# Start-up modulation vectors: the shift row of the first layer norm is projected, copied, transposed and stored in four 128-column pieces

A Trainium2 kernel in raw Bass, reviewed for correctness before it was run.

## The reference

~~~python
import numpy as np
import jax
import jax.numpy as jnp
def _softmax(x, axis=-1):
    return jax.nn.softmax(x, axis=axis)
def _gelu(x):
    return jax.nn.gelu(x, approximate=True)
def _silu(x):
    return jax.nn.silu(x)
def _sigmoid(x):
    return jax.nn.sigmoid(x)
def _layernorm(x, axis=-1, eps=1e-05):
    m = jnp.mean(x, axis=axis, keepdims=True)
    v = jnp.var(x, axis=axis, keepdims=True)
    return (x - m) / jnp.sqrt(v + eps)
def _scatter_add(tgt, idx, src, axis=0):
    return tgt.at[idx].add(src)
def _segment_sum(src, seg, n):
    return jax.ops.segment_sum(src, seg, n)
kernel_name = 'mk_adaln_d1_jaxref_r4_805883'
def setup_inputs(seed: int=0):
    np.random.seed(seed)
    _w = jnp.asarray
    def _L0_attn_setup():
        import jax, jax.numpy as jnp
        from jax import lax
        import numpy as np
        D_MODEL, D_STATE, D_CONV, DT_RANK = (512, 16, 4, 128)
        B, L = (2, 256)
        key = jax.random.key(seed)
        ks = jax.random.split(key, 6)
        return {'x': jax.random.normal(ks[0], (B, L, D_MODEL), dtype=jnp.float32), 'conv_w': jax.random.normal(ks[1], (D_MODEL, 1, D_CONV), dtype=jnp.float32) * 0.2, 'conv_b': jnp.zeros((D_MODEL,), dtype=jnp.float32), 'xproj_w': jax.random.normal(ks[2], (DT_RANK + 2 * D_STATE, D_MODEL), dtype=jnp.float32) * 0.02, 'dtproj_w': jax.random.normal(ks[3], (D_MODEL, DT_RANK), dtype=jnp.float32) * 0.05, 'dtproj_b': jnp.zeros((D_MODEL,), dtype=jnp.float32), 'A_log': jnp.zeros((D_MODEL, D_STATE), dtype=jnp.float32), 'D_skip': jnp.ones((D_MODEL,), dtype=jnp.float32)}
    _L0_attn_in = _L0_attn_setup()
    def _L0_ffn_setup():
        import jax, jax.numpy as jnp
        import numpy as np
        D = 512
        H_TOTAL = 2048
        E = 8
        K = 2
        HE = H_TOTAL // E
        B, S = (2, 512)
        key = jax.random.key(seed)
        ks = jax.random.split(key, 8)
        scale_up = 1.0 / np.sqrt(D)
        scale_dn = 1.0 / np.sqrt(HE)
        return {'x': jax.random.normal(ks[0], (B, S, D), dtype=jnp.float32), 'Wg1': jax.random.normal(ks[1], (E, D), dtype=jnp.float32) * 0.02, 'Wg2': jax.random.normal(ks[2], (E, E), dtype=jnp.float32) * 0.2, 'Wup': jax.random.uniform(ks[3], (E, HE, D), dtype=jnp.float32, minval=-scale_up, maxval=scale_up), 'bup': jax.random.uniform(ks[4], (E, HE), dtype=jnp.float32, minval=-scale_up, maxval=scale_up), 'Wdown': jax.random.uniform(ks[5], (E, D, HE), dtype=jnp.float32, minval=-scale_dn, maxval=scale_dn), 'bdown': jax.random.uniform(ks[6], (E, D), dtype=jnp.float32, minval=-scale_dn, maxval=scale_dn)}
    _L0_ffn_in = _L0_ffn_setup()
    _L0_c = _w((lambda *s: np.random.randn(*s).astype(np.float32) * 0.05)(4, 512))
    _L0_wmod = _w((lambda *s: np.random.randn(*s).astype(np.float32) * 0.05)(512, 6 * 512) * 512 ** (-0.5))
    _d = {'L0_attn_x': _L0_attn_in['x'], 'L0_attn_conv_w': _L0_attn_in['conv_w'], 'L0_attn_conv_b': _L0_attn_in['conv_b'], 'L0_attn_xproj_w': _L0_attn_in['xproj_w'], 'L0_attn_dtproj_w': _L0_attn_in['dtproj_w'], 'L0_attn_dtproj_b': _L0_attn_in['dtproj_b'], 'L0_attn_A_log': _L0_attn_in['A_log'], 'L0_attn_D_skip': _L0_attn_in['D_skip'], 'L0_ffn_Wg1': _L0_ffn_in['Wg1'], 'L0_ffn_Wg2': _L0_ffn_in['Wg2'], 'L0_ffn_Wup': _L0_ffn_in['Wup'], 'L0_ffn_bup': _L0_ffn_in['bup'], 'L0_ffn_Wdown': _L0_ffn_in['Wdown'], 'L0_ffn_bdown': _L0_ffn_in['bdown'], 'L0_c': _L0_c, 'L0_wmod': _L0_wmod}
    _x0 = _d['L0_attn_x']
    _d['L0_attn_x'] = jax.random.normal(jax.random.fold_in(jax.random.key(seed), 1), (4, 1024, 512), dtype=_x0.dtype)
    del _x0
    return _d
def reference(L0_attn_x, L0_attn_conv_w, L0_attn_conv_b, L0_attn_xproj_w, L0_attn_dtproj_w, L0_attn_dtproj_b, L0_attn_A_log, L0_attn_D_skip, L0_ffn_Wg1, L0_ffn_Wg2, L0_ffn_Wup, L0_ffn_bup, L0_ffn_Wdown, L0_ffn_bdown, L0_c, L0_wmod):
    def _L0_attn_ref(x, conv_w, conv_b, xproj_w, dtproj_w, dtproj_b, A_log, D_skip):
        import jax, jax.numpy as jnp
        from jax import lax
        import numpy as np
        D_MODEL, D_STATE, D_CONV, DT_RANK = (512, 16, 4, 128)
        B, L = (2, 256)
        b, l, d = x.shape
        k = conv_w.shape[-1]
        n = A_log.shape[-1]
        r = dtproj_w.shape[-1]
        xt = jnp.transpose(x, (0, 2, 1))
        xp = jnp.pad(xt, ((0, 0), (0, 0), (k - 1, 0)))
        u = lax.conv_general_dilated(xp, conv_w, window_strides=(1,), padding='VALID', feature_group_count=d) + conv_b[None, :, None]
        u_bld = jnp.transpose(u, (0, 2, 1))
        x_dbl = jnp.einsum('bld,ed->ble', u_bld, xproj_w)
        dt = x_dbl[..., :r]
        Bm = x_dbl[..., r:r + n]
        Cm = x_dbl[..., r + n:]
        delta = jax.nn.softplus(jnp.einsum('blr,dr->bld', dt, dtproj_w) + dtproj_b)
        A = -jnp.exp(A_log)
        deltaA = jnp.exp(delta[..., None] * A)
        deltaBu = delta[..., None] * Bm[:, :, None, :] * u_bld[..., None]
        def step(h, inp):
            dA, dBu, c = inp
            h = dA * h + dBu
            y = jnp.einsum('bdn,bn->bd', h, c)
            return (h, y)
        h0 = jnp.zeros((b, d, n), dtype=x.dtype)
        _, ys = lax.scan(step, h0, (jnp.transpose(deltaA, (1, 0, 2, 3)), jnp.transpose(deltaBu, (1, 0, 2, 3)), jnp.transpose(Cm, (1, 0, 2))))
        y = jnp.transpose(ys, (1, 0, 2)) + u_bld * D_skip
        return y
    def _L0_ffn_ref(x, Wg1, Wg2, Wup, bup, Wdown, bdown):
        import jax, jax.numpy as jnp
        import numpy as np
        D = 512
        H_TOTAL = 2048
        E = 8
        K = 2
        HE = H_TOTAL // E
        B, S = (2, 512)
        Bd, Sd, Dd = x.shape
        T = Bd * Sd
        xt = x.reshape(T, Dd)
        logits = jnp.tanh(xt @ Wg1.T) @ Wg2.T
        _, top_idx = jax.lax.top_k(logits, K)
        top_logits = jnp.take_along_axis(logits, top_idx, axis=1)
        top_scores = jax.nn.softmax(top_logits.astype(jnp.float32), axis=1).astype(logits.dtype)
        rows = jnp.arange(T)[:, None]
        scores = jnp.zeros_like(logits).at[rows, top_idx].set(top_scores)
        up = jnp.einsum('td,ehd->teh', xt, Wup) + bup
        h = jax.nn.silu(up)
        down = jnp.einsum('teh,eoh->teo', h, Wdown) + bdown
        out = jnp.einsum('te,teo->to', scores, down)
        return out.reshape(Bd, Sd, Dd)
    x = L0_attn_x
    mod = (_silu(L0_c) @ L0_wmod).reshape(L0_c.shape[0], 6, 1, -1)
    sa, ca, ga, sb, cb, gb = (mod[:, 0], mod[:, 1], mod[:, 2], mod[:, 3], mod[:, 4], mod[:, 5])
    ga = (2 * (ga >= 0) - 1) * jnp.maximum(jnp.abs(ga), 0.25)
    gb = (2 * (gb >= 0) - 1) * jnp.maximum(jnp.abs(gb), 0.25)
    h = _layernorm(x, axis=-1) * (1 + ca) + sa
    x = x + ga * _L0_attn_ref(h, L0_attn_conv_w, L0_attn_conv_b, L0_attn_xproj_w, L0_attn_dtproj_w, L0_attn_dtproj_b, L0_attn_A_log, L0_attn_D_skip)
    h = _layernorm(x, axis=-1) * (1 + cb) + sb
    x = x + gb * _L0_ffn_ref(h, L0_ffn_Wg1, L0_ffn_Wg2, L0_ffn_Wup, L0_ffn_bup, L0_ffn_Wdown, L0_ffn_bdown)
    return x
_drawn_inputs = setup_inputs
def setup_inputs(seed=0):
    import zlib
    import numpy as np
    out = dict(_drawn_inputs(seed))
    spreads = {'L0_attn_conv_b': (0.0, 0.294),
     'L0_attn_dtproj_b': (0.0, 0.8),
     'L0_attn_A_log': (0.0, 0.8),
     'L0_attn_D_skip': (1.0, 0.6)}
    factors = {'L0_attn_xproj_w': 4.319,
     'L0_attn_dtproj_w': 8.0,
     'L0_ffn_bup': 64.0,
     'L0_ffn_bdown': 8.0,
     'L0_ffn_Wup': 3.995,
     'L0_ffn_Wdown': 3.672}
    for name, (base, spread) in spreads.items():
        noise = np.random.default_rng([zlib.crc32(name.encode()), seed]).standard_normal(out[name].shape)
        drawn = base * np.exp(spread * noise) if base else spread * noise
        out[name] = jnp.asarray(drawn.astype(out[name].dtype))
    for name, factor in factors.items():
        out[name] = (out[name] * factor).astype(out[name].dtype)
    return out
~~~

## The kernel before

This version passed the check below.

Parts that the change does not touch are left out, as marked.

~~~python
import concourse.bass as bass
from concourse import mybir
from contextlib import ExitStack
from collections import Counter
T, D, NS, NC = 4096, 512, 16, 8
CT, FT = 512, 256
NE, NM = 8, 16
NF = 2 * NC
W = 4 * NS
NDA, NDB, NG = 2, 4, 3
NH, NWD = 3, 3
SPLIT = {NC - 1}
LAG = 6
F0 = 24
EMPTIED = {"rows": ("rcp", "rcp"), "rowz": ("rcq", "rcq"), "rt": ("mod", "mod"), "gbrows": ("gbcp", "gb0"), "tr": ("hm", "hm"),
           "bcp": ("bct", "bct"), "ct": ("ctm", "ctm"), "dtp": ("dtt", "dtt"), "dz": ("m", "m"),
           "ftr": ("fev", "fev"), "r1": ("r12", "tg"), "r2": ("r22", "lg"), "r5": ("r52", "stt"),
           "flip": ("acc", "acc"), "cpe": ("u3", "u3"), "skx": ("skc", "skc"), "gbt": ("gbm", "gbm"), "gbb": ("gbe", "gbe")}
ATTENTION = {
    "ldx": -6, "sta": (2, 2, 4, 6), "nma": 9, "stb": (11, 12, 14, 20), "rsa": 23, "pad": 39,
    "xn": (26, 27, 28, 31), "tr": (31, 33, 38, 38), "hm": (33, 36, 40, 40), "u3": (36, 37, 46, 46), "hc": 49,
    "ldxp": 41, "lddt": 83, "bcp": 59, "bcq": (59, 61, 64), "bct": 66, "bw": 76, "ct": 67, "ctm": 68, "dtp": 71,
# ... lines 23 to 25 left out
TAPS = [(40, 0, 2, None), (42, 0, 1, 40), (44, 1, 2, None), (46, 2, 2, None), (49, 0, 0, 46), (53, 3, 2, None),
# ... lines 27 to 35 left out
HEAD_TAPS = ((0, 2), (0, 1), (0, 0), (1, 2), (1, 1), (1, 0), (2, 2), (2, 1), (3, 2), (2, 0), (3, 1), (3, 0))
CONV_PE1 = ((2, (45, 47, 50, 51), 53), (3, (51, 55, 57, 59), 61))
SKIP_PE = {0: ((0, 3, 6, 11), (1, 4, 8, 14), (2, 4, 9, 11), (3, 9, 12, 14))}
ROUTER = {
# ... lines 40 to 59 left out
PAIR = {"sr": 0, "wd": 1, "up": (0, 2), "th": (4, 4), "ys": (6, 6), "t1": (4, 6), "g": (7, 9), "dn": (12, 14),
        "to": (18, 18), "fin": (21, 26), "out": (20, 28), "gbl": 22, "xa": 29}
FAST = {"sr": -5, "wd": -3, "up": (0, 2), "th": (3, 3), "ys": (4, 4), "t1": (3, 3), "g": (4, 6), "dn": (10, 13),
        "to": (14, 14), "fin": (19, 27), "out": (35, 35), "gbl": 21, "xa": 21}
TAIL = {"sr": -9, "wd": -11, "up": (-2, -1), "th": (3, 3), "ys": (6, 7), "t1": (4, 5), "g": (7, 7), "dn": (1, 14),
        "to": (16, 19), "fin": (18, 21), "out": (12, 29), "gbl": -4, "xa": 37}
PAIRS = [49, 56, 64, 73, 81, 89, 97, 107, 113, 120, 128, 137, 146, 153, 162, 170]
FAST_PAIRS = [51, 58, 64, 70, 76, 82, 87, 92, 99, 106, 111, 116, 123, 131, 142, 156]
TAIL_PAIRS = [71, 85, 100, 109, 120, 134, 138, 144, 150, 156, 165, 180, 185, 195, 202, 211]
SPLIT_FROM = (13, 3)
LOW = {"wh": (5, 5), "wl": 8, "gh": (9, 10), "gl": (9, 12), "dn": (18, 18)}
SPARE_FROM = (14, 4)
FIRST = ((4, ("gbt",)), (4, ("gbm",)), (8, ("gbb",)), (10, ("gbe",)), (11, ("rowz", 4)),
# ... lines 73 to 77 left out
SKIP = ((2, 10), (3, 12), (0, 14), (1, 14))
WARM = {"begin": 32, "proj": 4, "slot": 4}
# ... lines 80 to 132 left out
    if parts:
        at += [(b + h, ("wh", cs, p, i)) for i, h in enumerate(LOW["wh"])] + [(b + LOW["wl"], ("wl", cs, p))]
        at += [(b + h, (what, cs, 2 * p + i)) for what in ("gh", "gl") for i, h in enumerate(LOW[what])]
    for i, h in enumerate((LOW if parts else pair)["dn"]):
        at += [(b + h, ("dn", cs, 2 * p + i, 0)), (b + h, ("dn", cs, 2 * p + i, 1))]
    if p == NE - 1:
        for what in ("to", "fin", "out"):
            at += [(b + h, (what, cs, j)) for j, h in enumerate(pair[what])]
        if odd and c % 2 and c < NC - 1:
            at.append((b + pair["gbl"], ("gbl", c // 2 + 1)))
        if c + 2 + odd < NC:
            at.append((b + pair["xa"], ("xa", c + 2 + odd, odd)))
    return at
def head():
    a = [("begin",), ("warm", -1, WARM["begin"]), ("diag",)] + [("sta", 0, j) for j in range(4)] + [("rsa", 0)] + [("xn", 0, j) for j in range(4)]
    a += [("pad", 0), ("rows", 1), ("rcp", 1), ("rows", 0), ("rcp", 0), ("tr", 0, 0), ("rt", 1), ("mod", 1)]
    a += [("rt", 0), ("mod", 0)] + [("tr", 0, dt) for dt in (1, 2, 3)]
    for dt in range(4):
        a += [("hm", 0, dt)]
        a += [("cpe", 0, dt)] + [("cpq", 0, dt, tap) for tap in (1, 2, 3)] if dt in pe_tiles(0) else [("u3", 0, dt)]
    a += [("u3", 0, dt) for dt in sorted(pe_tiles(0))]
    a += [("hc", 0), ("ldxp", 0), ("ldb",), ("rows", 2)] + [("conv", 0, dt, tap) for dt, tap in HEAD_TAPS]
    a += [("decay",), ("warm", -2, WARM["proj"])]
    a += [("lddt", 0), ("rcp", 2), ("bcp", 0), ("dtp", 0)]
    a += [(what, 0, kk) for kk in (1, 2, 3) for what in ("bcq", "dtq")] + [("rt", 2), ("mod", 2)]
    a += [("bct", 0), ("dtt", 0), ("bw", 0), ("br", 0, 0), ("br", 0, 1), ("ct", 0), ("ctm", 0)]
    for dt in range(4):
        a += [("dz", 0, dt), ("ab", 0, dt), ("m", 0, dt), ("ex", 0, dt)]
    a += [("gbrows",), ("ldx", 1), ("wu", 0), ("wu", 1), ("bdz",), ("ldc",), ("ln", 0)]
    a += [("del", 0, 0), ("du", 0, 0), ("da", 0, 0, 0), ("gbcp",), ("dbu", 0, 0, 0), ("del", 0, 1), ("du", 0, 1), ("dbu", 0, 0, 1)]
    return a
def schedule():
# ... lines 165 to 228 left out
def adaln_kernel(nc, x, pvec, alog, ct, wmod, xpT, dtT, wg1T, wg2T, wupT, bup, wdT, bdn, out):
    f32, f32r, u32 = mybir.dt.float32, mybir.dt.float32r, mybir.dt.uint32
    ALU, ACT = mybir.AluOpType, mybir.ActivationFunctionType
    EPS = 1e-5
    ctx = ExitStack()
    with ctx:
        def sb(name, shape, dt=f32):
            return ctx.enter_context(nc.sbuf_tensor(name, shape, dt))
        ACC = sb("ACC", [128, 10, D])
        at_u = nc.sbuf_base
        U = sb("U", [128, 4, CT])
        at_delp = nc.sbuf_base
        DELP = sb("DELP", [128, 2, 4, CT + 3])
        DEL = DELP[:, :, :, 3:CT + 3]
        at_du = nc.sbuf_base
        DU = sb("DU", [128, 2, 4, CT])
        BR = sb("BR", [128, 2, CT])
        DB = sb("DB", [128, NDB, CT])
        H = sb("H", [128, NH, 4, CT])
        G = sb("G", [128, NG, FT])
        TY = sb("TY", [128, 4 * FT])
        XT = sb("XT", [128, 4 * D])
        XH = XT[:, 0:4 * FT]
        TO = XT[:, 4 * FT:4 * D].rearrange("p (j d) -> p j d", j=2)
        TH = TY[:, 0:2 * FT].rearrange("p (s t) -> p s t", s=2)
        YS = TY[:, 2 * FT:4 * FT].rearrange("p (s t) -> p s t", s=2)
        SR = sb("SR", [128, 2, FT])
        H2H = sb("H2H", [128, 2, 4, FT], f32r)
        H2L = sb("H2L", [128, 2, 4, FT], f32r)
        WUH = sb("WUH", [128, 4, 2048], f32r)
        WUL = sb("WUL", [128, 4, 2048], f32r)
        WD = sb("WD", [128, NWD, 2, D])
        GB = sb("GB", [128, D])
        PV = sb("PV", [128, 4, 7])
        BUP = sb("BUP", [128, NM])
        BUPH = sb("BUPH", [128, NM])
        AN = sb("AN", [128, 4, NS])
        MOD = sb("MOD", [128, 5, 4, 4])
        DGA = sb("DGA", [128, 4, 4])
        WG1 = sb("WG1", [128, 4, NE])
        WG2 = sb("WG2", [NE, NE])
        BDN = sb("BDN", [96, D], f32r)
        ID = sb("ID", [128, 128])
        ONE = sb("ONE", [128, 1])
        MH = sb("MH", [128, 4])
        IO = sb("IO", [128, 104])
        CTM = sb("CTM", [128, 2, 4, NS])
        ST = sb("ST", [128, NS, 4])
        HC = sb("HC", [128, 4, 3])
        ABS, AMV, ARS, ANM = [sb(f"NA{i}", [128, 4, k]) for i, k in enumerate((6, 2, 1, 1))]
        ASM, ANG, ASQ = [sb(f"NB{i}", [128, 4]) for i in range(3)]
        FSM, FNG, FSQ = [sb(f"NG{i}", [128, 2]) for i in range(3)]
        FRS, FNM = [sb(f"NF{i}", [128, 2, 1]) for i in range(2)]
        JUNK = sb("JUNK", [128, 3, D])
        GBC = sb("GBC", [128, 2, 16])
        LG = sb("LG", [128, 2, NE])
        MX = sb("MX", [128, 2, NE])
        IX = sb("IX", [128, 2, NE], u32)
        IXF = sb("IXF", [128, 2, NE])
        RS = sb("RS", [128, 4, 2])
# ... lines 289 to 291 left out
        SHI = sb("SHI", [128, 2, NE], f32r)
        STT = sb("STT", [104, FT])
        STR = sb("STR", [96, FT], f32r)
        XN2 = XH.rearrange("p (j d) -> p j d", j=2)
        H2F = XH.rearrange("p (j d t) -> p d j t", j=2, d=4)
        HHV, HLV = [[z[:, h].rearrange("p d (j t) -> p d j t", j=2) for h in range(2)] for z in (H2H, H2L)]
        WS = [XH, TY[:]]
        TG, SCT, BDX = STT[0:NE], STT[96:96 + NE], XT[0:96, 4 * FT:4 * FT + D]
        banks = [ctx.enter_context(nc.psum_tensor(f"pb{i}", [128, 512], f32)) for i in range(8)]
        DA, DN = banks[0:2], banks[6:8]
        bscr = nc.dram_tensor("bscr", [NC, NS, CT], f32).ap()
        sscr = nc.dram_tensor("sscr", [2 * NC, NE, FT], f32).ap()
        gscr = nc.dram_tensor("gscr", [4, D], f32).ap()
# ... lines 305 to 308 left out
        CTX = H[:, 1, 3, 0:16].rearrange("p (k b) -> p k b", k=4)
        SC = ST[:, 12:16]
        MT1, MT2 = H[:, 1, 3, 32:48], H[:, 1, 3, 48:64]
        WD0 = WD[:, 0:2].rearrange("p r k d -> p (r k) d")
        WM = [WD0, H[:, 2], XT[:].rearrange("p (k d) -> p k d", k=4), WD0, DEL[:, 1], DU[:, 1]]
        WDH = nc.alloc_sbuf_tensor_at("WDH", [128, 2, 2, D], f32r, offset=at_du)
        WDL = nc.alloc_sbuf_tensor_at("WDL", [128, 2, 2, D], f32r, offset=at_u)
        GHL = nc.alloc_sbuf_tensor_at("GHL", [128, 2, 4, FT], f32r, offset=at_delp)
        GR0, GR1 = ACC[0:4, 8], ACC[0:4, 9]
        RW = [ACC[0:4, i] for i in (2, 3, 6, 7, 2)]
        DGX = [z.rearrange("p s (k m) -> p (s k) m", k=2) for z in (SR[:], G[:, 0:2])]
        order = schedule()
        nth, tally = {}, Counter()
        for task in order:
            tally[task[0]] += 1
            nth[task] = tally[task[0]]
        at = {task: i for i, task in enumerate(order)}
        bank_of, freed = {}, {}
        held, last = {b: None for b in range(2, 8)}, {b: -1 for b in range(2, 8)}
        for task in order:
            what, *k = task
            if what in EMPTIED:
                early = at[EMPTIED[what][0], *k] < at["scan", 1, 0, 0]
                b = min(range(2, 7) if early else range(2, 5), key=lambda b: last[b])
                bank_of[task], freed[task] = b, held[b]
                held[b] = (EMPTIED[what][0], *k)
                last[b] = at[held[b]]
        S = {}
        for name in ("id0", "id", "wrm", "one", "mh", "io", "sc0", "sc", "an0", "an", "buph", "modp", "rcp", "rcq", "rtp", "mod",
                     "clamp", "dga", "gbp", "gb0", "gbt", "gbm", "gbclamp", "gbb", "gbe", "diag", "cpe", "skp", "skc", "whi", "wlo", "bs", "mv", "rs", "xn", "pad", "tr", "hm",
                     "u3", "hc", "conv", "cvs", "cva", "bcp", "bct", "ct", "ctm", "dtp", "dtt", "dz", "ab", "m", "ex", "ln", "del",
                     "du", "ud", "ug", "da", "dbu", "scan", "st", "flip", "acc", "asm", "ang", "asq", "fsm", "fng", "fsq", "frs", "fxn", "ftr", "fev",
                     "hh", "hl", "g1", "tg", "g2", "lg", "rt", "sel", "bdz", "bdh", "bdl", "e1", "p0", "ixf", "r5", "stt", "up", "th", "ys", "t1", "g", "bm",
                     "dn0", "dn1", "to", "fin",
                     "wh", "wl", "gh", "gl", "d_ctx", "d_x", "d_pv", "d_alog", "d_wm0", "d_wmh", "d_xh", "d_wm1", "d_wm2", "d_wm3", "d_wm4", "d_wm5", "d_wg1",
                     "d_wg2", "d_bup", "d_bdn", "d_xa0", "d_xa1", "d_xp", "d_dtp", "d_bw", "d_br0", "d_br1", "d_gs",
                     "d_gb", "d_wu0", "d_wu1", "d_wd0", "d_wd1", "d_wd2", "d_sw", "d_sr0", "d_sr1", "d_o0",
                     "d_o1", "d_o2", "d_o3"):
            S[name] = ctx.enter_context(nc.semaphore(f"s_{name}"))
        def work_bank(eng, task):
            past = freed[task]
            if past is not None:
                sem = next(sem for done, sem in EMPTIED.values() if done == past[0])
                eng.wait_ge(S[sem], nth[past] * (2 if sem in ("fev", "stt") else 1))
# ... lines 353 to 359 left out
        def diag_of(dt):
            return DGX[dt - 2]
        def rows_done(g):
            return 1 + [t[1] for t in order if t[0] == "rows" or (t[0] == "rowy" and t[2] == 3)].index(g)
        def tap_done(eng, c, dt, tap):
# ... lines 365 to 371 left out
        def up_free(eng, i):
            if in_spare(i) and not in_spare(i - 2):
                eng.wait_ge(S["scan"], max(nth["scan", NC - 1, NS - 1, r] for r in range(4)))
                return
            before = i - 2 if in_spare(i) or in_spare(i - 1) else i - 1
# ... lines 377 to 402 left out
        def select(eng, what, cs):
            if what == "sel1":
                if cs == 0:
                    eng.wait_ge(S["io"], 5)
                else:
                    eng.wait_ge(S["r5"], cs)
                eng.wait_ge(S["ixf"], cs + 1)
                eng.wait_ge(S["rt"], 6 * cs + 5)
                for j in range(2):
                    eng.tensor_scalar(S1[:, j], IO[:], IXF[:, j, 0:1], P1[:, j:j + 1], ALU.is_equal,
                                      ALU.mult).then_inc(S["sel"], 1)
            else:
                eng.wait_ge(S["rt"], 6 * cs + 6)
                for j in range(2):
                    eng.tensor_scalar(S2[:, j], IO[:], IXF[:, j, 1:2], P2[:, j:j + 1], ALU.is_equal,
# ... lines 418 to 426 left out
        def _(eng):
            for task in order:
                what, *k = task
                if what == "begin":
# ... lines 431 to 433 left out
                    eng.dma_start(PV[:], pvec).then_inc(S["d_pv"], 16)
                    eng.dma_start(WM[1], wm_v[1]).then_inc(S["d_wm1"], 16)
                    eng.dma_start(WM[0][:, 0:2], wm_v[0][:, 0:2]).then_inc(S["d_wm0"], 16)
                    eng.dma_start(WM[0][:, 2:4], wm_v[0][:, 2:4]).then_inc(S["d_wmh"], 16)
                    eng.wait_ge(S["d_wmh"], 16)
                    eng.dma_start(AN[:], alog).then_inc(S["d_alog"], 16)
                    eng.dma_start(WM[2], wm_v[2]).then_inc(S["d_wm2"], 16)
                elif what == "ldb":
                    eng.dma_start(WM[5], wm_v[5]).then_inc(S["d_wm5"], 16)
                    eng.dma_start(ACC[:, 0:2], x_v[0][:, 0:2]).then_inc(S["d_xa0"], 16)
                    eng.dma_start(ACC[:, 4:6], x_v[0][:, 2:4]).then_inc(S["d_xa1"], 16)
                elif what == "ldc":
                    eng.dma_start(WM[4], wm_v[4]).then_inc(S["d_wm4"], 16)
                    eng.wait_ge(S["modp"], rows_done(0))
                    eng.dma_start(WM[3], wm_v[3]).then_inc(S["d_wm3"], 16)
                    eng.dma_start(WG1[:], wg1T.rearrange("(k p) e -> p k e", p=128)).then_inc(S["d_wg1"], 16)
                    eng.dma_start(WG2[:], wg2T).then_inc(S["d_wg2"], 16)
# ... lines 451 to 461 left out
                elif what == "ldxp":
                    eng.wait_ge(S["tr"], nth["tr", k[0], 3])
                    eng.dma_start(xp_of(k[0]), xpT.rearrange("(k p) e -> p k e", p=128)).then_inc(S["d_xp"], 16)
                elif what == "lddt":
# ... lines 466 to 492 left out
                elif what == "xa":
# ... lines 494 to 497 left out
                    if c == 1:
                        eng.wait_ge(S["rtp"], 5)
                    if c >= 2 + h:
                        eng.wait_ge(S[f"d_o{2 * h}"], 16 * (c - 2 - h + 1))
# ... lines 502 to 555 left out
        def _(eng):
            for task in order:
# ... lines 558 to 589 left out
                elif what == "bdz":
                    eng.wait_ge(S["modp"], rows_done(2))
                    eng.memset(BDX, 0.0).then_inc(S["bdz"], 1)
                elif what == "nma":
# ... lines 594 to 598 left out
                elif what == "pad":
                    c = k[0]
                    if c == 1:
                        eng.wait_ge(S["modp"], rows_done(4))
                    if c >= 2:
                        eng.wait_ge(S["da"], slot(c - 2, NS - 1, 3) + 1)
                    if c % 2:
                        eng.wait_ge(S["hc"], c // 2 + 1)
                        eng.tensor_copy(hm_of(c)[:, :, 0:3], HC[:]).then_inc(S["pad"], 1)
                    else:
                        eng.memset(hm_of(c)[:, :, 0:3], 0.0).then_inc(S["pad"], 1)
                elif what == "cva":
                    c, dt, tap = k
# ... lines 612 to 614 left out
                elif what == "hc" and k[0] % 2 == 0:
                    c = k[0]
                    eng.wait_ge(S["hm"], nth["hm", c, 3])
                    if c > 1:
                        eng.wait_ge(S["pad"], c)
                    eng.tensor_copy(HC[:], hm_of(c)[:, :, 512:515]).then_inc(S["hc"], 1)
                elif what == "del" and k[0]:
# ... lines 622 to 649 left out
                elif what == "r4":
                    cs = k[0]
                    eng.wait_ge(S["rt"], 6 * cs + 4)
                    eng.tensor_copy(IXF[:], IX[:]).then_inc(S["ixf"], 1)
                elif what in ("sel1", "sel2") and k[0] < NF - 2:
# ... lines 655 to 696 left out
        def _(eng):
# ... lines 698 to 704 left out
            for task in order:
                what, *k = task
                if what == "begin":
                    eng.wait_ge(S["d_ctx"], 16)
                    eng.activation(SC, CTX, ACT.Tanh, scale=0.5).then_inc(S["sc0"], 1)
                    eng.wait_ge(S["id"], 1)
                    for x in range(2):
                        eng.activation(H2H[:, 0, 0, x * 128:x * 128 + 128], ID[:], ACT.Copy).then_inc(S["wrm"], 1)
                elif what == "decay":
                    eng.wait_ge(S["d_alog"], 16)
                    eng.activation(AN[:], AN[:], ACT.Exp).then_inc(S["an0"], 1)
                elif what == "diag":
                    eng.wait_ge(S["d_pv"], 16)
                    eng.wait_ge(S["id"], 1)
                    for dt in sorted(pe_tiles(1)):
                        for tap in range(4):
                            t = eng.activation(diag_of(dt)[:, tap], ID[:], ACT.Copy, scale=par(dt, tap))
                    t.then_inc(S["diag"], 1)
                elif what == "skc":
                    c, j = k
                    eng.wait_ge(S["skp"], nth["skp", c, j])
                    eng.activation(acc_tile(c, j), banks[bank_of["skx", c, j]][:], ACT.Copy).then_inc(S["skc"], 1)
                elif what == "gbe":
                    eng.wait_ge(S["gbb"], 1)
                    eng.activation(GR1, banks[bank_of["gbb",]][0:4, :], ACT.Copy).then_inc(S["gbe"], 1)
                elif what == "rcq":
                    g = k[0]
                    eng.wait_ge(S["modp"], rows_done(g))
                    if g == 4:
                        eng.wait_ge(S["rtp"], nth["rt", 0])
                    eng.activation(RW[g], banks[bank_of["rowz", g]][0:4, :], ACT.Copy).then_inc(S["rcq"], 1)
                elif what == "gbcp":
                    eng.wait_ge(S["gbp"], 1)
                    eng.activation(GR0, banks[bank_of["gbrows",]][0:4, :], ACT.Copy).then_inc(S["gb0"], 1)
                elif what == "sta" and k[0]:
                    c, j = k
# ... lines 741 to 752 left out
                    eng.activation(acc_tile(c, jj), acc_tile(c, jj), ACT.Copy, accum_out=FSM[:, j:j + 1]).then_inc(
                        S["fsm"], 1)
                elif what == "fsu":
                    cs, j = k
                    eng.wait_ge(S["fng"], cs + 1)
                    eng.activation(square_out(eng, "fsq"), acc_tile(cs // 2, 2 * (cs % 2) + j), ACT.Square,
                                   bias=FNG[:, j:j + 1], accum_out=FSQ[:, j:j + 1]).then_inc(S["fsq"], 1)
                elif what == "xn":
                    c, j = k
                    if j == 0:
                        eng.wait_ge(S["rs"], 3 * c + 4)
                    eng.activation(xn_of(c)[:, j], xn_of(c)[:, j], ACT.Identity, scale=ARS[:, j],
                                   bias=ANM[:, j]).then_inc(S["xn"], 1)
                elif what == "hm":
                    c, dt = k
                    if c == 0 and dt == 0:
                        eng.wait_ge(S["mod"], max(nth["mod", 0], nth["mod", 1]))
                        eng.wait_ge(S["d_pv"], 16)
                    if c == 1 and dt == 0:
                        eng.wait_ge(S["modp"], rows_done(4))
                    eng.wait_ge(S["tr"], nth["tr", c, dt])
                    eng.activation(hm_of(c)[:, dt, 3:515], banks[bank_of["tr", c, dt]][:], ACT.Identity,
                                   scale=shift(1, dt, c), bias=shift(0, dt, c)).then_inc(S["hm"], 1)
                elif what == "u3":
                    c, dt = k
                    if c > 0 and nth[task] == 4 * c + 1:
                        eng.wait_ge(*skip_done(c - 1))
                    if dt in pe_tiles(c):
                        eng.wait_ge(S["cpe"], nth["cpe", c, dt])
                        eng.activation(U[:, dt], banks[bank_of["cpe", c, dt]][:], ACT.Identity,
                                       bias=par(dt, 4)).then_inc(S["u3"], 1)
                        continue
# ... lines 785 to 787 left out
                elif what == "cvs":
                    c, dt, tap = k
                    i = nth[task]
                    if i == upto("cvs", c - 1) + 1:
                        eng.wait_ge(S["tr"], nth["tr", c, 3])
                    eng.wait_ge(S["pad"], c + 1)
                    if i > 2:
                        eng.wait_ge(S["cva"], i - 2)
                    eng.activation(xn_of(c)[:, 2 + i % 2], hm_of(c)[:, dt, tap:tap + 512], ACT.Copy,
                                   scale=par(dt, tap)).then_inc(S["cvs"], 1)
                elif what == "bct":
                    c = k[0]
                    eng.wait_ge(S["bcp"], c + 1)
                    eng.activation(bct_of(c), banks[bank_of["bcp", c]][0:32, :], ACT.Copy).then_inc(S["bct"], 1)
                elif what == "ctm":
                    c = k[0]
# ... lines 804 to 809 left out
                elif what == "dtt":
                    c = k[0]
                    eng.wait_ge(S["dtp"], c + 1)
                    eng.activation(dtt_of(c), banks[bank_of["dtp", c]][:], ACT.Copy).then_inc(S["dtt"], 1)
                elif what == "ab":
                    c, dt = k
# ... lines 816 to 818 left out
                    eng.wait_ge(S["dz"], nth["dz", c, dt])
                    eng.activation(xn_of(c)[:, dt], banks[bank_of["dz", c, dt]][:], ACT.Abs, bias=par(dt, 5)).then_inc(
                        S["ab"], 1)
                elif what == "m" and k[0]:
                    c, dt = k
                    if dt == 0 and c % 2 == 0:
                        eng.wait_ge(S["hc"], c // 2 + 1)
                    eng.activation(DEL[:, c % 2, dt], banks[bank_of["dz", c, dt]][:], ACT.Relu, bias=par(dt, 5)).then_inc(
                        S["m"], 1)
                elif what == "ex":
# ... lines 829 to 831 left out
                elif what == "ln":
                    c = k[0]
                    if c == 0:
                        eng.wait_ge(S["one"], 1)
                    for dt in range(4):
                        eng.wait_ge(S["ex"], 4 * c + dt + 1)
# ... lines 838 to 850 left out
                elif what == "da":
# ... lines 852 to 854 left out
                    if i == 0:
                        eng.wait_ge(S["an"], 1)
                    if n == 0:
                        eng.wait_ge(S["del"], nth["del", c, qs[-1]])
# ... lines 859 to 868 left out
                elif what == "st":
                    c, n = k
                    if c == 0 and n == 12:
                        eng.wait_ge(S["modp"], 5)
                    eng.wait_ge(S["scan"], slot(c, n, 3) + 1)
                    if c in SPLIT:
# ... lines 875 to 895 left out
                elif what == "fev":
                    cs, h = k
                    c = cs // 2
                    if cs == 0 and h == 0:
                        eng.wait_ge(S["mod"], max(nth["mod", 4], nth["mod", 3]))
                    eng.wait_ge(S["ftr"], nth["ftr", cs, h])
                    for dt in (2 * h, 2 * h + 1):
# ... lines 903 to 915 left out
                elif what == "r12":
# ... lines 917 to 919 left out
                    eng.wait_ge(S["g1"], cs + 1)
                    eng.activation(TG, banks[bank_of["r1", cs]][0:NE, 0:FT], ACT.Tanh).then_inc(S["tg"], 1)
                elif what == "e1":
                    cs = k[0]
                    eng.wait_ge(S["rt"], 6 * cs + 2)
                    for j in range(2):
                        eng.activation(PE1[:, j:j + 1], MX[:, j, 0:1], ACT.Exp, scale=-1.0,
# ... lines 927 to 929 left out
                elif what == "r52":
                    cs = k[0]
                    eng.wait_ge(S["r5"], cs + 1)
                    if cs:
                        eng.wait_ge(S["d_sw"], 16 * cs)
                        eng.wait_ge(S["bm"], 2 * cs)
                    eng.activation(SCT, banks[bank_of["r5", cs]][96:104, 0:FT], ACT.Copy).then_inc(S["stt"], 1)
                    eng.activation(STR[:], banks[bank_of["r5", cs]][0:96, 0:FT], ACT.Copy).then_inc(S["stt"], 1)
                elif what == "wh":
                    cs, p, half = k
# ... lines 940 to 954 left out
                elif what == "th":
                    cs, m = k
                    i = cs * NM + m
                    if i == 0:
                        eng.wait_ge(S["buph"], 1)
                        eng.wait_ge(S["wlo"], 16)
                    if i >= 2:
# ... lines 962 to 970 left out
        def _(eng):
            def clamp(src, dst, tmp, sem, n0):
# ... lines 973 to 977 left out
                eng.wait_ge(sem, n0 + 3)
                eng.scalar_tensor_tensor(out=dst, in0=dst, scalar=0.25, in1=tmp, op0=ALU.max, op1=ALU.mult).then_inc(
                    sem, 1)
            for task in order:
                what, *k = task
                if what == "begin":
                    eng.wait_ge(S["sc0"], 1)
                    eng.scalar_tensor_tensor(out=SC, in0=SC, scalar=1.0, in1=CTX, op0=ALU.add,
                                             op1=ALU.mult).then_inc(S["sc"], 1)
                    eng.wait_ge(S["sc"], 1)
                    eng.tensor_scalar(SC, SC, 0.5, None, ALU.mult).then_inc(S["sc"], 1)
                elif what == "decay":
                    eng.wait_ge(S["an0"], 1)
                    eng.tensor_scalar(AN[:], AN[:], -1.0, None, ALU.mult).then_inc(S["an"], 1)
                elif what == "late":
                    eng.wait_ge(S["d_bup"], 16)
                    eng.tensor_scalar(BUPH[:], BUP[:], 0.5, None, ALU.mult).then_inc(S["buph"], 1)
                elif what == "rcp":
                    g = k[0]
                    eng.wait_ge(S["modp"], rows_done(g))
                    eng.tensor_copy(RW[g], banks[bank_of["rows", g]][0:4, :]).then_inc(S["rcp"], 1)
                elif what == "mod":
                    g = k[0]
                    src = banks[bank_of["rt", g]][:, 0:16]
                    dst = MOD[:, g].rearrange("p d b -> p (d b)")
                    eng.wait_ge(S["rtp"], nth["rt", g])
                    if g in (1, 4):
                        eng.tensor_scalar(dst, src, 1.0, None, ALU.add).then_inc(S["mod"], 1)
                    elif g == 2:
                        eng.tensor_copy(MT1, src).then_inc(S["mod"], 1)
                        eng.wait_ge(S["mod"], nth[task])
                        clamp(MT1, dst, MT2, S["clamp"], 0)
                        eng.wait_ge(S["clamp"], 4)
# ... lines 1011 to 1013 left out
                    else:
                        eng.tensor_copy(dst, src).then_inc(S["mod"], 1)
                elif what == "bdl":
                    eng.wait_ge(S["bdh"], 2)
                    eng.tensor_tensor(BDN[64:96], BDX[64:96], BDN[64:96].bitcast(f32), ALU.subtract).then_inc(
                        S["bdl"], 1)
                elif what == "gbm":
                    eng.wait_ge(S["gbt"], 1)
                    eng.tensor_copy(GBC[:, 0], banks[bank_of["gbt",]][:, 0:16]).then_inc(S["gbm"], 1)
                    eng.wait_ge(S["gbm"], 1)
                    clamp(GBC[:, 0], GBC[:, 0], GBC[:, 1], S["gbclamp"], 0)
# ... lines 1025 to 1031 left out
                elif what == "conv":
                    c, dt, tap = k
                    if tap == 2:
                        if dt == 0:
                            eng.wait_ge(S["pad"], c + 1)
                        eng.wait_ge(S["u3"], nth["u3", c, dt])
                    else:
# ... lines 1039 to 1041 left out
                elif what == "m" and k[0] == 0:
# ... lines 1043 to 1046 left out
                    eng.tensor_scalar(DEL[:, 0, dt], banks[bank_of["dz", c, dt]][:], par(dt, 5), 0.0, ALU.add,
                                      ALU.max).then_inc(S["m"], 1)
                elif what == "del" and k[0] == 0:
                    c, dt = k
# ... lines 1051 to 1100 left out
                elif what == "r22":
                    cs = k[0]
                    eng.wait_ge(S["g2"], cs + 1)
                    eng.tensor_copy(LG[:].rearrange("p j e -> p (j e)"), banks[bank_of["r2", cs]][:, 0:16]).then_inc(
                        S["lg"], 1)
                elif what == "r3":
                    cs = k[0]
                    eng.wait_ge(S["lg"], cs + 1)
                    for j in range(2):
                        eng.max(MX[:, j], LG[:, j]).then_inc(S["rt"], 1)
                elif what == "r31":
                    cs = k[0]
                    eng.wait_ge(S["rt"], 6 * cs + 2)
                    if cs:
                        eng.wait_ge(S["ixf"], cs)
                    for j in range(2):
                        eng.max_index(IX[:, j], MX[:, j], LG[:, j]).then_inc(S["rt"], 1)
                elif what == "r41":
                    eng.wait_ge(S["p0"], k[0] + 1)
                    eng.reciprocal(P1, P0).then_inc(S["rt"], 1)
                elif what == "r42":
                    cs = k[0]
                    eng.wait_ge(S["rt"], 6 * cs + 5)
                    eng.tensor_tensor(P2, PE1, P1, ALU.mult).then_inc(S["rt"], 1)
                elif what in ("sel1", "sel2") and k[0] >= NF - 2:
                    select(eng, what, k[0])
# ... lines 1127 to 1147 left out
                                             scalar=BUP[:, m:m + 1], in1=SR[:, m // 2 % 2], op0=ALU.add,
                                             op1=ALU.mult).then_inc(S["ys"], 1)
                elif what == "to":
                    cs, j = k
                    if j == 0:
                        eng.wait_ge(S["d_gb"], 16 * (cs // 4 + 1))
                        eng.wait_ge(S["bdl"], 1)
                    if cs:
                        eng.wait_ge(S["fin"], nth["fin", cs - 1, j])
                    eng.wait_ge(S[f"dn{j}"], NM * (cs + 1))
                    eng.tensor_tensor(TO[:, j], DN[j][:], GB[:], ALU.mult).then_inc(S["to"], 1)
        @block.tensor
        def _(eng):
            for task in order:
                what, *k = task
                if what in ("rows", "rowz"):
                    g = k[0]
                    eng.wait_ge(S["sc"], 2)
                    eng.wait_ge(S[f"d_wm{g}"], 16)
                    b = work_bank(eng, task)[0:4, :]
                    for kk in range(4 if what == "rows" else 1):
                        if g == 0 and kk == 2:
                            eng.wait_ge(S["d_wmh"], 16)
                        t = eng.matmul(b, SC[:, kk, :], WM[g][:, kk, :], start=kk == 0, stop=kk == 3)
                    if what == "rows":
                        t.then_inc(S["modp"], 1)
                elif what == "rowy":
                    g, kk = k
                    t = eng.matmul(banks[bank_of["rowz", g]][0:4, :], SC[:, kk, :], WM[g][:, kk, :], start=False,
                                   stop=kk == 3)
                    if kk == 3:
                        t.then_inc(S["modp"], 1)
                elif what == "rt":
                    g = k[0]
                    if g < 3:
                        eng.wait_ge(S["rcp"], nth["rcp", g])
                    else:
                        eng.wait_ge(S["rcq"], nth["rcq", g])
                    b = work_bank(eng, task)
                    for dt in range(4):
                        t = eng.transpose(b[:, dt * 4:dt * 4 + 4], RW[g][:, dt * 128:dt * 128 + 128], ID[0:4, 0:4])
                    t.then_inc(S["rtp"], 1)
                elif what == "warm":
                    if k[0] == -1:
                        eng.wait_ge(S["wrm"], 2)
                    for _ in range(k[1]):
                        eng.matmul(DN[1][:, 0:FT], H2H[:, 0, 0, 0:128], H2H[:, 0, 0], start=True, stop=True)
                elif what == "gbrows":
                    eng.wait_ge(S["d_wm5"], 16)
                    b = work_bank(eng, task)[0:4, :]
                    for kk in range(3):
                        eng.matmul(b, SC[:, kk, :], WM[5][:, kk, :], start=kk == 0, stop=False)
                    eng.matmul(b, SC[:, 3, :], WM[5][:, 3, :], start=False, stop=True).then_inc(S["gbp"], 1)
                elif what == "gbt":
                    eng.wait_ge(S["gb0"], 1)
# ... lines 1203 to 1212 left out
                elif what == "cpe":
                    c, dt = k
                    eng.wait_ge(S["diag"], 1)
                    eng.wait_ge(S["pad"], c + 1)
                    eng.wait_ge(S["hm"], nth["hm", c, dt])
                    b = work_bank(eng, task)
# ... lines 1219 to 1237 left out
                elif what == "tr":
                    c, dt = k
                    b = work_bank(eng, task)
                    for j in range(4):
                        if dt == 0:
                            eng.wait_ge(S["xn"], 4 * c + j + 1)
                        t = eng.transpose(b[:, j * 128:j * 128 + 128], xn_of(c)[:, j, dt * 128:dt * 128 + 128], ID[:])
                    t.then_inc(S["tr"], 1)
                elif what == "bcp":
                    c = k[0]
# ... lines 1248 to 1374 left out
def kernel(L0_attn_x, L0_attn_conv_w, L0_attn_conv_b, L0_attn_xproj_w, L0_attn_dtproj_w, L0_attn_dtproj_b,
# ... lines 1376 to 1401 left out
    for name, a in ins.items():
        a = np.ascontiguousarray(a)
        arrays[f"in_{name}"] = a
        args.append(nc.dram_tensor(f"in_{name}", a.shape, mybir.dt.from_np(a.dtype), kind="ExternalInput").ap())
    args.append(nc.dram_tensor("out_0", (T, D), mybir.dt.float32, kind="ExternalOutput").ap())
# ... lines 1407 to 1410 left out
~~~

## The change

At start-up the first `hm` tiles wait for the whole shift vector (g = 0), which takes a 512-column projection, a row copy, four transposes and a final copy. The change cuts that chain into four 128-column pieces, so projection, copy, transpose and store of successive pieces interleave with the `tr` transposes of chunk 0. Each `hm` tile then waits only for its own piece. Four new semaphores (`rwc`, `rcc`, `rtc`, `mdc`) carry the pieces, while the last piece keeps signalling `modp`, `rcp` and `mod` for the rest of the kernel.

~~~diff
--- before.py
+++ after.py
@@ -144,10 +144,14 @@
             at.append((b + pair["xa"], ("xa", c + 2 + odd, odd)))
     return at
 def head():
     a = [("begin",), ("warm", -1, WARM["begin"]), ("diag",)] + [("sta", 0, j) for j in range(4)] + [("rsa", 0)] + [("xn", 0, j) for j in range(4)]
-    a += [("pad", 0), ("rows", 1), ("rcp", 1), ("rows", 0), ("rcp", 0), ("tr", 0, 0), ("rt", 1), ("mod", 1)]
-    a += [("rt", 0), ("mod", 0)] + [("tr", 0, dt) for dt in (1, 2, 3)]
+    a += [("pad", 0), ("rows", 1), ("rcp", 1), ("rows", 0), ("rt", 1), ("mod", 1), ("rcc", 0), ("tr", 0, 0)]
+    for dt in range(4):
+        a += [("rt", 0) if dt == 0 else ("rtc", dt)]
+        if dt < 3:
+            a += [("rowc", dt + 1), ("tr", 0, dt + 1)]
+        a += [("mod", 0) if dt == 3 else ("mdc", dt)] + ([("rcp", 0) if dt == 2 else ("rcc", dt + 1)] if dt < 3 else [])
     for dt in range(4):
         a += [("hm", 0, dt)]
         a += [("cpe", 0, dt)] + [("cpq", 0, dt, tap) for tap in (1, 2, 3)] if dt in pe_tiles(0) else [("u3", 0, dt)]
     a += [("u3", 0, dt) for dt in sorted(pe_tiles(0))]
@@ -333,9 +337,9 @@
                 bank_of[task], freed[task] = b, held[b]
                 held[b] = (EMPTIED[what][0], *k)
                 last[b] = at[held[b]]
         S = {}
-        for name in ("id0", "id", "wrm", "one", "mh", "io", "sc0", "sc", "an0", "an", "buph", "modp", "rcp", "rcq", "rtp", "mod",
+        for name in ("id0", "id", "wrm", "one", "mh", "io", "sc0", "sc", "an0", "an", "buph", "modp", "rwc", "rcc", "rtc", "mdc", "rcp", "rcq", "rtp", "mod",
                      "clamp", "dga", "gbp", "gb0", "gbt", "gbm", "gbclamp", "gbb", "gbe", "diag", "cpe", "skp", "skc", "whi", "wlo", "bs", "mv", "rs", "xn", "pad", "tr", "hm",
                      "u3", "hc", "conv", "cvs", "cva", "bcp", "bct", "ct", "ctm", "dtp", "dtt", "dz", "ab", "m", "ex", "ln", "del",
                      "du", "ud", "ug", "da", "dbu", "scan", "st", "flip", "acc", "asm", "ang", "asq", "fsm", "fng", "fsq", "frs", "fxn", "ftr", "fev",
                      "hh", "hl", "g1", "tg", "g2", "lg", "rt", "sel", "bdz", "bdh", "bdl", "e1", "p0", "ixf", "r5", "stt", "up", "th", "ys", "t1", "g", "bm",
@@ -764,10 +768,12 @@
                     eng.activation(xn_of(c)[:, j], xn_of(c)[:, j], ACT.Identity, scale=ARS[:, j],
                                    bias=ANM[:, j]).then_inc(S["xn"], 1)
                 elif what == "hm":
                     c, dt = k
-                    if c == 0 and dt == 0:
-                        eng.wait_ge(S["mod"], max(nth["mod", 0], nth["mod", 1]))
+                    if c == 0:
+                        eng.wait_ge(S["mod"], nth["mod", 0 if dt == 3 else 1])
+                        if dt < 3:
+                            eng.wait_ge(S["mdc"], dt + 1)
                         eng.wait_ge(S["d_pv"], 16)
                     if c == 1 and dt == 0:
                         eng.wait_ge(S["modp"], rows_done(4))
                     eng.wait_ge(S["tr"], nth["tr", c, dt])
@@ -991,8 +997,20 @@
                     eng.tensor_scalar(AN[:], AN[:], -1.0, None, ALU.mult).then_inc(S["an"], 1)
                 elif what == "late":
                     eng.wait_ge(S["d_bup"], 16)
                     eng.tensor_scalar(BUPH[:], BUP[:], 0.5, None, ALU.mult).then_inc(S["buph"], 1)
+                elif task == ("rcp", 0) or what == "rcc":
+                    dt = 3 if what == "rcp" else k[0]
+                    if dt == 3:
+                        eng.wait_ge(S["modp"], rows_done(0))
+                    else:
+                        eng.wait_ge(S["rwc"], dt + 1)
+                    sl = slice(dt * 128, dt * 128 + 128)
+                    eng.tensor_copy(RW[0][:, sl], banks[bank_of["rows", 0]][0:4, sl]).then_inc(S[what], 1)
+                elif task == ("mod", 0) or what == "mdc":
+                    dt = 3 if what == "mod" else k[0]
+                    eng.wait_ge(S["rtc"], dt + 1)
+                    eng.tensor_copy(MOD[:, 0, dt], banks[bank_of["rt", 0]][:, dt * 4:dt * 4 + 4]).then_inc(S[what], 1)
                 elif what == "rcp":
                     g = k[0]
                     eng.wait_ge(S["modp"], rows_done(g))
                     eng.tensor_copy(RW[g], banks[bank_of["rows", g]][0:4, :]).then_inc(S["rcp"], 1)
@@ -1159,16 +1177,26 @@
         @block.tensor
         def _(eng):
             for task in order:
                 what, *k = task
-                if what in ("rows", "rowz"):
+                if task == ("rows", 0) or what == "rowc":
+                    dt = 0 if what == "rows" else k[0]
+                    if dt == 0:
+                        eng.wait_ge(S["sc"], 2)
+                        eng.wait_ge(S["d_wm0"], 16)
+                        eng.wait_ge(S["d_wmh"], 16)
+                        work_bank(eng, task)
+                    sl = slice(dt * 128, dt * 128 + 128)
+                    for kk in range(4):
+                        t = eng.matmul(banks[bank_of["rows", 0]][0:4, sl], SC[:, kk, :], WM[0][:, kk, sl], start=kk == 0,
+                                       stop=kk == 3)
+                    t.then_inc(S["modp" if dt == 3 else "rwc"], 1)
+                elif what in ("rows", "rowz"):
                     g = k[0]
                     eng.wait_ge(S["sc"], 2)
                     eng.wait_ge(S[f"d_wm{g}"], 16)
                     b = work_bank(eng, task)[0:4, :]
                     for kk in range(4 if what == "rows" else 1):
-                        if g == 0 and kk == 2:
-                            eng.wait_ge(S["d_wmh"], 16)
                         t = eng.matmul(b, SC[:, kk, :], WM[g][:, kk, :], start=kk == 0, stop=kk == 3)
                     if what == "rows":
                         t.then_inc(S["modp"], 1)
                 elif what == "rowy":
@@ -1176,8 +1204,18 @@
                     t = eng.matmul(banks[bank_of["rowz", g]][0:4, :], SC[:, kk, :], WM[g][:, kk, :], start=False,
                                    stop=kk == 3)
                     if kk == 3:
                         t.then_inc(S["modp"], 1)
+                elif task == ("rt", 0) or what == "rtc":
+                    dt = 0 if what == "rt" else k[0]
+                    if dt == 0:
+                        work_bank(eng, task)
+                    if dt == 3:
+                        eng.wait_ge(S["rcp"], nth["rcp", 0])
+                    else:
+                        eng.wait_ge(S["rcc"], dt + 1)
+                    eng.transpose(banks[bank_of["rt", 0]][:, dt * 4:dt * 4 + 4], RW[0][:, dt * 128:dt * 128 + 128],
+                                  ID[0:4, 0:4]).then_inc(S["rtc"], 1)
                 elif what == "rt":
                     g = k[0]
                     if g < 3:
                         eng.wait_ge(S["rcp"], nth["rcp", g])
~~~

## The check

The check is the build for the chip, then a run in the instruction-level simulator with its race detector on. The run must end, and the outputs must be finite and agree with the reference within bounds. The ways it can end:

A. it passes
B. a data race: two accesses to the same memory (SBUF, PSUM or DRAM) that nothing orders, a PSUM bank conflict among them
C. a semaphore race: a wait that different increments can meet, or an increment or clear that is not ordered with a wait and can change what the wait sees
D. deadlock or hang: instructions wait on each other for ever, whether the build finds the cycle, the simulator stops, or the run times out
E. NaN or inf turns up in an output or on the way
F. wrong values: finite, but they differ from the reference by more than the check allows
G. a read of memory that was never written or still holds another tile's data, or an access out of bounds
H. the build refuses the kernel: no space, an operand or instruction that the hardware rules do not allow, or a check of the builder such as low-precision accumulation
I. the chip stops the program with an error

## The review, before the run

**Order after the change.** PE runs rows 1, rows 0, rt 1, tr 0, rt 0, rowc 1, tr 1, rtc 1, rowc 2, tr 2, rtc 2, rowc 3, tr 3, rtc 3. DVE runs rcp 1, mod 1, rcc 0, mdc 0, rcc 1, mdc 1, rcc 2, mdc 2, rcp 0, mod 0.

**Row bank, PE writes against DVE reads.** `rowc` dt+1 follows `rt`/`rtc` dt on PE, and that task waits `S["rcc"], dt + 1`. The copy of piece dt has therefore finished before the next matmul touches the bank. Each piece closes its group before the next `start`. The Trainium skill's PSUM page says such a start clears written-bits and not data. Safe.

**Transpose bank.** `rtc` 1 must not write while `mdc` 0 reads the same bank. It waits `rcc` ≥ 2, and DVE issues `rcc` 1 after `mdc` 0. `rtc` 2 is covered the same way by `rcc` 2, and `rtc` 3 by `rcp` 0. Safe given in-order completion, which the existing `diag` signal also relies on.

**Bank reuse.** Replaying the allocator from bank 2:
- rows 1 takes 2, rows 0 takes 3, rt 1 takes 4, tr 0 takes 5, rt 0 takes 6.
- tr 1 reuses 2 and tr 2 reuses 4.
- tr 3 reuses bank 3, freed by `("rcp", 0)`, which stands later in the order.

`rcp` 0 needs only rowc 3 and rtc 2, both ahead of tr 3 on PE, so there is no cycle there.

**Counts that were kept.**
- `modp`: rows 1 gives 1 and rowc 3 gives 2, so `rows_done(0)` = 2 holds.
- `rcp`: rcp 1, then rcp 0, giving 2.
- `mod`: mod 1, then mod 0, giving 2.
- `rwc`, `rcc` and `mdc` reach 3 and `rtc` reaches 4, matching their waits.

**`hm`.** It waits `mod` ≥ 1 plus `mdc` ≥ dt+1, or `mod` ≥ 2 for dt 3. Its MOD slices are written before they are read.

**Shapes and semaphore supply.** The slices `WM[0][:, kk, sl]`, `RW[0][:, sl]` and `MOD[:, 0, dt]` fit. About 145 named semaphores are below the 256 on the core, of which some are reserved.

**`rtp`, the least trustworthy place.** The generic `rt` branch ends in `t.then_inc(S["rtp"], 1)`. The new branch catches `("rt", 0)` first and ends in `.then_inc(S["rtc"], 1)` for all four pieces. Nothing raises `rtp` for g = 0 any more. The last piece keeps its old signal for `modp`, `rcp` and `mod`, but not for `rtp`.

The waits still count that task. `nth` is tallied from the order by task name, and `("rt", 0)` is still in it. So `nth["rt", 1]` = 1, `nth["rt", 0]` = 2 and `nth["rt", 2]` = 3.

- `mod` 1 waits `rtp` ≥ 1 and is met.
- `mod` 2 runs `eng.wait_ge(S["rtp"], nth["rt", g])`, that is ≥ 3. Only rt 1 and rt 2 have incremented by then, so the value is 2 and DVE stops in the head.

PE cannot easily get past this to a later `rt`. The `dz` banks for chunk 0 are emptied by `m` on DVE, which sits behind `mod` 2. The bank of rt 2 is itself released only by `mod` 2.

Even if a later `rt` did raise the count, the total over the kernel is now four. The last `mod` needs 5, and the load queue's `xa` for chunk 1 has `eng.wait_ge(S["rtp"], 5)`. Neither can ever be met.

`rcq` 4 waits `nth["rt", 0]` = 2. That is now reached by rt 2, which comes after all four pieces on PE, so it adds no race.

**Numerics.** Each output column has the same four-term accumulation as before, so values would not change.

Chances: A 3%, B 2%, C 1%, D 91%, E 0.5%, F 0.5%, G 0.5%, H 1%, I 0.5%.

Forecast: D

## The result

The version deadlocked.

~~~text
DeadlockException: Deadlock detected!
simulate(): machine quiescent with 24 timeline(s) still parked — deadlock:
  core 0 I-1150: parked on SemWait { wait: SyncWait { sync_type: semaphore, id: 159, ant_name: Some("s_du"), wait_mode: sem_ge_imm, wait_value: Some(1), wait_reg: None }, receive_overhead_ns: 8 }
  core 0 I-13387: parked on DeviceAcquire { device: Engine { engine: PE, component: WAIT_STAGE }, role: OTHER, parts: DeviceParts { mask: 65535, mode: 0 } }
  core 0 I-13387: parked on SemWait { wait: SyncWait { sync_type: semaphore, id: 119, ant_name: Some("s_mod"), wait_mode: sem_ge_imm, wait_value: Some(3), wait_reg: None }, receive_overhead_ns: 29 }
  core 0 I-13389: parked on DeviceAcquire { device: Engine { engine: PE, component: WAIT_STAGE }, role: OTHER, parts: DeviceParts { mask: 65535, mode: 0 } }
  core 0 I-13391: parked on DeviceAcquire { device: Engine { engine: PE, component: WAIT_STAGE }, role: OTHER, parts: DeviceParts { mask: 65535, mode: 0 } }
  core 0 I-13393: parked on DeviceAcquire { device: Engine { engine: PE, component: WAIT_STAGE }, role: OTHER, parts: DeviceParts { mask: 65535, mode: 0 } }
  core 0 I-4313: parked on SemWait { wait: SyncWait { sync_type: semaphore, id: 153, ant_name: Some("s_dz"), wait_mode: sem_ge_imm, wait_value: Some(2), wait_reg: None }, receive_overhead_ns: 8 }
  core 0 I-4315: parked on DeviceAcquire { device: Engine { engine: Activation, component: WAIT_STAGE }, role: OTHER, parts: DeviceParts { mask: 65535, mode: 0 } }
  core 0 I-4318: parked on DeviceAcquire { device: Engine { engine: Activation, component: WAIT_STAGE }, role: OTHER, parts: DeviceParts { mask: 65535, mode: 0 } }
  core 0 I-79: parked on SemWait { wait: SyncWait { sync_type: semaphore, id: 122, ant_name: Some("s_gbp"), wait_mode: sem_ge_imm, wait_value: Some(1), wait_reg: None }, receive_overhead_ns: 0 }
  core 0 I-8514: parked on SemWait { wait: SyncWait { sync_type: semaphore, id: 118, ant_name: Some("s_rtp"), wait_mode: sem_ge_imm, wait_value: Some(3), wait_reg: None }, receive_overhead_ns: 7 }
  core 0 I-8516: parked on DeviceAcquire { device: Engine { engine: DVE, component: WAIT_STAGE }, role: OTHER, parts: DeviceParts { mask: 65535, mode: 0 } }
  core 0 I-8518: parked on DeviceAcquire { device: Engine { engine: DVE, component: WAIT_STAGE }, role: OTHER, parts: DeviceParts { mask: 65535, mode: 0 } }
  core 0 I-8520: parked on DeviceAcquire { device: Engine { engine: DVE, component: WAIT_STAGE }, role: OTHER, parts: DeviceParts { mask: 65535, mode: 0 } }
[cut]
~~~

## The repair

A later version passed the same check. Against the failing version:

~~~diff
--- before.py
+++ after.py
@@ -1002,19 +1002,22 @@
                     dt = 3 if what == "rcp" else k[0]
                     if dt == 3:
                         eng.wait_ge(S["modp"], rows_done(0))
                     else:
                         eng.wait_ge(S["rwc"], dt + 1)
                     sl = slice(dt * 128, dt * 128 + 128)
                     eng.tensor_copy(RW[0][:, sl], banks[bank_of["rows", 0]][0:4, sl]).then_inc(S[what], 1)
                 elif task == ("mod", 0) or what == "mdc":
                     dt = 3 if what == "mod" else k[0]
-                    eng.wait_ge(S["rtc"], dt + 1)
+                    if dt == 3:
+                        eng.wait_ge(S["rtp"], nth["rt", 0])
+                    else:
+                        eng.wait_ge(S["rtc"], dt + 1)
                     eng.tensor_copy(MOD[:, 0, dt], banks[bank_of["rt", 0]][:, dt * 4:dt * 4 + 4]).then_inc(S[what], 1)
                 elif what == "rcp":
                     g = k[0]
                     eng.wait_ge(S["modp"], rows_done(g))
                     eng.tensor_copy(RW[g], banks[bank_of["rows", g]][0:4, :]).then_inc(S["rcp"], 1)
                 elif what == "mod":
                     g = k[0]
                     src = banks[bank_of["rt", g]][:, 0:16]
                     dst = MOD[:, g].rearrange("p d b -> p (d b)")
@@ -1208,19 +1211,19 @@
                 elif task == ("rt", 0) or what == "rtc":
                     dt = 0 if what == "rt" else k[0]
                     if dt == 0:
                         work_bank(eng, task)
                     if dt == 3:
                         eng.wait_ge(S["rcp"], nth["rcp", 0])
                     else:
                         eng.wait_ge(S["rcc"], dt + 1)
                     eng.transpose(banks[bank_of["rt", 0]][:, dt * 4:dt * 4 + 4], RW[0][:, dt * 128:dt * 128 + 128],
-                                  ID[0:4, 0:4]).then_inc(S["rtc"], 1)
+                                  ID[0:4, 0:4]).then_inc(S["rtp" if dt == 3 else "rtc"], 1)
                 elif what == "rt":
                     g = k[0]
                     if g < 3:
                         eng.wait_ge(S["rcp"], nth["rcp", g])
                     else:
                         eng.wait_ge(S["rcq"], nth["rcq", g])
                     b = work_bank(eng, task)
                     for dt in range(4):
                         t = eng.transpose(b[:, dt * 4:dt * 4 + 4], RW[g][:, dt * 128:dt * 128 + 128], ID[0:4, 0:4])
~~~

## Which parts matter

Each of these was run through the same check:

- only the part of the repair at lines 1011 to 1011 (from `eng.wait_ge(S["rtc"], dt + 1)`) of the failing version: deadlocked, as before
- only the part of the repair at lines 1217 to 1217 (from `ID[0:4, 0:4]).then_inc(S["rtc"], 1)`) of the failing version: deadlocked, as before

## Why

**The fault.** The old `rt` branch handled every group and ended in `t.then_inc(S["rtp"], 1)`. The change puts a new branch before it, `elif task == ("rt", 0) or what == "rtc":`. All four of its transposes end in `.then_inc(S["rtc"], 1)`, so group 0 no longer raises `rtp`. The waits on `rtp` still count that task: `nth` is tallied from the order by task name, and `("rt", 0)` is still there. In `head` it stands second among the `rt` tasks, so `nth["rt", 1]` is 1, `nth["rt", 0]` is 2 and `nth["rt", 2]` is 3.

**Order of events.** `("rt", 2)` stands in `head` directly before `("mod", 2)`. PE has raised `rtp` once for group 1 and raises it once more for group 2, so the value is 2. On DVE, `mod` 2 runs `eng.wait_ge(S["rtp"], nth["rt", g])`, which asks for 3. That is the entry parked on `s_rtp` with `wait_value: Some(3)`, followed by DVE entries stuck in the wait stage. It is the only printed wait on `rtp` that asks for 3.

PE runs on past `mod` 2 in the order and parks on `s_mod` at 3. The third increment of `mod` belongs to `mod` 2, after `mod` 1 and `mod` 0. This value is what `work_bank` asks for when a bank was last held by `("rt", 2)`, because `EMPTIED` frees that bank with `mod`. So PE, later in the order, waits for DVE at `mod` 2. DVE waits for an increment that no earlier PE task gives and that PE cannot now reach.

The Activation engine is parked on `s_dz` at 2, which is the value `ab` asks for at the second tile. So `dz` 0 0 was signalled and `dz` 0 1 was not. PE therefore most likely stopped taking a bank for `dz` 0 1, although the `dz` branch is among the lines left out. The entries on `s_gbp` and `s_du` fit engines further down the same order. In the printed lines `gbp` is raised only by `gbrows`, which PE would reach later.

Reaching a later `rt` would not have cured the counts. Five `rt` tasks are counted and only four raise `rtp`, so `eng.wait_ge(S["rtp"], 5)` in `xa` could never be met.

**The repair.** It has two parts, and the runs show that neither is enough alone.

- The line `.then_inc(S["rtp" if dt == 3 else "rtc"], 1)` gives `rtp` its group 0 increment back, when the last piece is done. Alone, it leaves `rtc` at 3 while `mod` 0 still waits `S["rtc"], dt + 1` = 4, so DVE would stop at `mod` 0.
- The change to `mod` 0 makes it wait `S["rtp"], nth["rt", 0]` = 2. Alone, `rtp` is 1 at that point. The next raise is `rt` 2, which waits for `rcp` 2, and that stands behind `mod` 0 on DVE.

Both single-part runs deadlocked. Their messages are not printed, so those two stopping places come from the code.

Together the parts make `rtp` 1, 2, 3 in the order that `nth` counts. This is a cure: every printed wait on `rtp` again has the count it was written for. The chunked projection, the copies, the bank use and the `hm` waits are unchanged by the repair and were not the fault, though the reuse of the bank of `rt` 2 is most likely where PE stopped.

## On a chip

A chip would hang too: `mod` 2 waits for a value that PE never supplies, whatever the timing. This rests on the code's own counts and on the Trainium skill's page on debugging hangs, which names unsatisfiable semaphore waits as a cause of kernel hangs. No chip run is shown.

## The review in hindsight

The forecast and the cause were right. The deciding step was to ask which signals the last piece kept and which it lost: "The last piece keeps its old signal for `modp`, `rcp` and `mod`, but not for `rtp`." The review then compared the increments with `nth` and got "`mod` 2 runs `eng.wait_ge(S["rtp"], nth["rt", g])`, that is ≥ 3", the wait and the value that the tool printed.

For "PE cannot easily get past this to a later `rt`" the review gave two reasons. The run supports the second, that the bank of `rt` 2 is released only by `mod` 2, since PE was parked on `s_mod` at 3. The first, that `m` on DVE empties the `dz` banks, is also true of the code but was not the wait at which PE stopped. This does not touch the conclusion, because the review also showed that the total of four could never reach 5.

## What to carry to other kernels

When a task gets a special branch ahead of a general one, list every semaphore the general branch raised and check that the special branch still raises each as often as before, and after all the work that the signal stood for. Where waits are computed from a tally of task names, a task that stays in the order but no longer signals leaves the waits on that semaphore for it and for later tasks too high, so count the increments against the largest wait as well as the nearest. When moving a signal from one semaphore to another, change the waits on both together: here each half of the repair alone still deadlocked.
